# A change to a kernel

A Trainium2 kernel in raw Bass. Each change is traced through the code before it is run; then its result is given, and at the end why.

## The inputs

From the reference program:

~~~python
kernel_name = 'mk_conv_seq_d2_conv_nchw32_r4_f5168c'
~~~

The reference program's inputs, by name, type and shape:

~~~text
x: float32 [16, 32, 32, 32]
L0_conv_w1: float32 [32, 32, 3, 3]
L0_conv_b1: float32 [32]
L0_conv_w2: float32 [32, 64, 3, 3]
L0_conv_b2: float32 [32]
L0_conv_w3: float32 [32, 96, 3, 3]
L0_conv_b3: float32 [32]
L0_conv_w4: float32 [32, 128, 3, 3]
L0_conv_b4: float32 [32]
L0_conv_w5: float32 [32, 160, 3, 3]
L0_conv_b5: float32 [32]
L0_conv_w6: float32 [32, 160, 3, 3]
L0_conv_b6: float32 [32]
L0_conv_H: float32 [32, 32]
L1_conv_w1: float32 [192, 32, 1, 1]
L1_conv_w2: float32 [192, 1, 3, 3]
L1_conv_w3: float32 [32, 192, 1, 1]
~~~

## The kernel

This version passes the check below. Parts that the changes do not touch are left out, as marked.

~~~python
import numpy as np
import concourse.bass as bass
from concourse import mybir
from contextlib import ExitStack
F32 = mybir.dt.float32
F32R = mybir.dt.float32r
F16 = mybir.dt.float16
BF16 = mybir.dt.bfloat16
ALU = mybir.AluOpType
ACT = mybir.ActivationFunctionType
AX = mybir.AxisListType
B, C, S = 16, 32, 32
PX = S * S
NP = 128
PAIRS = B // 2
BATCH = 4
NB = B // BATCH
PLANES = 192
NG = PLANES // C
NT = NG * NB
QMAX = 7.0
SMALL = 1e-8
MAGIC = 12582912.0
IN_BF16 = MAGIC + 0x4340
ZERO = 192.0
HALF = 512
GRANT = 4
MADE = 12
ROWS = 8
RUN = 2 * S
PITCH = RUN + 8
DSZ = ROWS * PITCH
HALO = PITCH
OWN_T, OWN_T2, HALO_M2, HALO_P4 = 0, 32, 64, 96
PH = S // 2
FS = PH + 1
FIELD = FS * FS
CUT = 386
SLOT = 3 * CUT
# ... lines 40 to 42 left out
WX = W3 + NG * 16
W2 = WX + NG * 9
MIX = 9 * C
def by_rows(pixels):
    return pixels.rearrange("p (a l b) -> p a b l", l=S, b=2)
def fields_phase(keep, batch, m, q):
    pi, pl = q // 2, q % 2
    two = keep.fields[32 * q:32 * q + 32, batch, FIELD * m:FIELD * (m + 2)]
    return two.rearrange("p (m l i) -> p m l i", m=2, i=FS)[:, :, pl:pl + PH, pi:pi + PH]
def values_phase(keep, batch, m, q):
    return keep.values[32 * q:32 * q + 32, batch, m:m + 2]
def dense_block(nc, block, semaphore, x_res, x_pads, x_mix, w_conv, bias, w_mix, h_cols, h_rows, b6, w_int, ident_in, keep):
    with ExitStack() as ctx:
        def sb(name, shape, dt=F32):
            return ctx.enter_context(nc.sbuf_tensor(name, shape, dt))
        sem = semaphore
        NM = 6
        ALONE = (2, 5)
# ... lines 61 to 72 left out
        D = [[sb(f"D{f}{u}", [NP, 2, ROWS, PITCH], F32R) for u in range(2)] for f in range(4)]
        r = [sb(f"r{u}", [64, 8, 2, S]) for u in range(2)]
        part = [sb(f"part{u}", [64, 8, 2, S]) for u in range(2)]
        F = [sb(f"F{u}", [NP, 2, HALF]) for u in range(2)]
        F_hl = [sb(f"F_hl{u}", [NP, 2, 2, HALF], F32R) for u in range(2)]
        X4 = [sb(f"X4{u}", [96, 2, HALF], F32R) for u in range(2)]
        Y = sb("Y", [NP, 2, 8, MIX])
# ... lines 80 to 83 left out
        sums_ps = ctx.enter_context(nc.psum_tensor("sums_ps", [NP, 4, HALF], F32))
        mix_ps = ctx.enter_context(nc.psum_tensor("mix_ps", [NP, 4, HALF], F32))
# ... lines 86 to 109 left out
        int_in, id_in, stat_ready, stat_turned = sem("int_in"), sem("id_in"), sem("stat_ready"), sem("stat_turned")
        top_ready, spread, chain = sem("top_ready"), sem("spread"), sem("chain")
        scales_ready = sem("scales_ready")
        def steps(eng, step):
# ... lines 114 to 121 left out
        def own(f, u, h):
            return D[f][u][0:64, h, :, 4:4 + RUN].rearrange("p a (l b) -> p a b l", b=2)
        def conv_sums(s, u):
            return (mix_ps if is_first(s) else sums_ps)[:, 2 * u:2 * u + 2]
        def own_sum(s, u, f):
            return conv_sums(s, u)[64:NP, (f - 1) // 2, :]
        def side_sums(s, u, f):
            if f == 4:
                return conv_sums(s, u)[:, 0, :]
            return sums_ps[:, 2 * u + 1, :] if is_first(s) else mix_ps[:, u, :]
        def banks(p, u):
            return sums_ps if not u and is_before_last(p) else mix_ps
        def is_first(s):
            return isinstance(s, int) and s == 0
        def has_finish(s):
            return not (isinstance(s, int) and s < 2)
        def is_second(s):
            return isinstance(s, int) and s == 1
        def is_last(s):
            return isinstance(s, int) and s == PAIRS
        def is_before_last(s):
            return isinstance(s, int) and s == PAIRS - 1
        def mixed(p, u):
            at = 0 if is_before_last(p) else PX // 4 * u
            return banks(p, u)[0:96, :, at:at + PX // 4] if is_before_last(p) else mix_ps[0:96, :, at:at + PX // 4]
        def no_next(s):
            return isinstance(s, int) and s >= PAIRS - 1
        @block.sync
        def _(sp):
            def load_x(s, p):
                for u in range(2):
                    sp.dma_start(x_own[p][u][:].rearrange("c a n -> c (a n)"),
                                 x_pads[s * 2 + u]).then_inc(x_in[p][u], 16)
# ... lines 155 to 162 left out
            def gather_x(s, u):
                if not is_first(s):
                    sp.wait_ge(f_lo[u], s)
                sp.dma_start(F[u][0:32].rearrange("p h n -> p (h n)"), x_mix[s * 2 + u]).then_inc(f0_in[u], 16)
# ... lines 167 to 269 left out
            def high_2(s, u):
                act.wait_ge(added[u], s * 2 + 1)
                nc.scalar.activation(own(2, u, 0), part[u][:], ACT.Relu).then_inc(high2_done[u], 1)
            def halo_2(s):
                act.wait_ge(own_ready[0], s * 3 + 2)
                flat = D[2][0][:].bitcast(F32).rearrange("p h a n -> p h (a n)")
                act.dma_start(flat[HALO_P4:HALO_P4 + 32, :, 0:DSZ - HALO],
                              flat[OWN_T:OWN_T + 32, :, HALO:DSZ]).then_inc(halo_in[2][0], 16)
            def high_f(s, u):
                act.wait_ge(f0_in[u], s * 16 + 16)
                act.wait_ge(f_in[u], s * 64 + 64)
                act.wait_ge(f2_in[u], s * 32 + 32)
                if not is_first(s):
                    act.wait_ge(y_done, (s - 1) * 16 + 8 * (u + 1))
                nc.scalar.activation(F_hl[u][:, 0], F[u][:], ACT.Relu).then_inc(f_hi[u], 1)
# ... lines 285 to 292 left out
            def copy_4(u):
                for h in range(2):
                    k = slice(32 * h, 32 * h + 32)
                    last = nc.scalar.activation(X4[u][64:96, h], part[u][k].rearrange("p a b l -> p (a b l)"),
                                                ACT.Relu)
                last.then_inc(x4_copied[u], 1)
            def take_mix(p, u, groups=range(8)):
                n = p * 2 + u
                act.wait_ge(s1_done, p + GRANT)
                for g in groups:
                    act.wait_ge(y_done, n * 8 + g + 1)
                    nc.scalar.activation(Y[:, u, g], banks(p, u)[:, g % 4, 0:MIX], ACT.Copy).then_inc(y_out, 1)
# ... lines 305 to 312 left out
            def high_w(n):
                act.wait_ge(w_in[n], 16)
                nc.scalar.activation(w_hl[:, 0, n].rearrange("p d m -> p (d m)"), w_raw[:, n, :],
                                     ACT.Copy).then_inc(w_hi, 1)
            def high_mix():
                act.wait_ge(mix_in, 16)
                nc.scalar.activation(mix_hl[:, 0], mix_raw[:, 0], ACT.Copy).then_inc(w_hi, 1)
                nc.scalar.activation(mix4_hl[:], mix_raw[0:96, 1], ACT.Copy).then_inc(w_hi, 1)
# ... lines 321 to 376 left out
        def _(dve):
# ... lines 378 to 387 left out
            def split_2(s, u):
                dve.wait_ge(high2_done[u], s + 1)
                for b in range(2):
                    last = nc.vector.scalar_tensor_tensor(
                        out=own(2, u, 1)[:, :, b, :], in0=part[u][:, :, b, :], scalar=0.0,
                        in1=own(2, u, 0)[:, :, b, :].bitcast(F32), op0=ALU.max, op1=ALU.subtract)
                last.then_inc(own_ready[u], 1)
            def add_first(s, f, u):
                dve.wait_ge(part_out[u], s * 2 + f // 2)
                dve.wait_ge(conv_done[u], s * 3 + (1 if f == 2 else 3))
                nc.vector.tensor_tensor(out=part[u][:], in0=by_rows(side_sums(s, u, f))[64:NP], in1=part[u][:],
                                        op=ALU.add).then_inc(part_added[u], 1)
            def add_second(s, f, u):
                dve.wait_ge(part_added[u], s * 2 + f // 2)
                nc.vector.tensor_tensor(out=part[u][:], in0=by_rows(side_sums(s, u, f))[0:64], in1=part[u][:],
                                        op=ALU.add).then_inc(added[u], 1)
            def add_parts(s, f, u):
                add_first(s, f, u)
                add_second(s, f, u)
            def low_x(s, odd, u):
                dve.wait_ge(x_hi[u], s + 1)
                nc.vector.tensor_tensor(
                    out=D[0][u][:, 1], in0=x_own[odd][u][:],
                    in1=D[0][u][:, 0].bitcast(F32), op=ALU.subtract).then_inc(x_split[u], 1)
            def low_f(s, u):
                dve.wait_ge(f_hi[u], s + 1)
                nc.vector.scalar_tensor_tensor(out=F_hl[u][:, 1], in0=F[u][:], scalar=0.0,
                                               in1=F_hl[u][:, 0].bitcast(F32), op0=ALU.max,
                                               op1=ALU.subtract).then_inc(f_lo[u], 1)
# ... lines 417 to 424 left out
            def turn_s1(p, u):
                n = p * 2 + u
                dve.wait_ge(s1_done, p + (1 + GRANT + (u if is_before_last(p) else 0)))
                dve.wait_ge(s3_done, n + (GRANT - 1))
                nc.vector.transpose(
                    Zt[:, u, :].rearrange("p (o l) -> p o l", l=S),
                    mixed(p, u).rearrange("p j (g o) -> p o g j", o=C)).then_inc(zt_done, 1)
            def turn_back(p, u):
                dve.wait_ge(s3_done, p * 2 + u + (1 + GRANT))
                nc.vector.transpose(
                    St[:, u].rearrange("p (l i) -> p l i", i=C),
                    banks(p, u)[:, 2 + u, 0:PX // 4].rearrange("p (o l) -> p l o", o=C)).then_inc(st_done, 1)
# ... lines 437 to 451 left out
            def largest(p, odd, batch):
                dve.wait_ge(sum_done, p * 2 + 2)
                m = 2 * (1 - odd)
                nc.vector.tensor_reduce(keep.mx[:, bass.ts(p, 1)], keep.values[:, batch, m:m + 2],
                                        AX.XYZ, ALU.max, apply_absolute_value=True).then_inc(mx_done, 1)
            def largest_last(u):
                dve.wait_ge(sum_done, 2 * PAIRS - 1 + u)
                nc.vector.tensor_reduce(keep.mx[:, PAIRS - 1 + u:PAIRS + u], keep.values[:, NB - 1, 2 + u],
                                        AX.XY, ALU.max, apply_absolute_value=True).then_inc(mx_done, 1)
            def into_fields(odd, batch):
                m = 2 * (1 - odd)
                for q in range(4):
                    nc.vector.tensor_copy(fields_phase(keep, batch, m, q), values_phase(keep, batch, m, q))
            done = [0]
            def link(ins):
                done[0] += 1
                ins.then_inc(chain, 1)
                dve.wait_ge(chain, done[0])
            def weight_peaks():
                w = w_raw[:].rearrange("p n m -> p (n m)")
                dve.wait_ge(int_in, 16)
                nc.vector.tensor_reduce(stat[:, 0:1], w[:, 0:W1], AX.X, ALU.max, apply_absolute_value=True)
                nc.vector.tensor_reduce(stat[:, 1:2], w[:, WX:W2], AX.X, ALU.max, apply_absolute_value=True)
                nc.vector.tensor_reduce(stat[:, 2:3], w[:, W1:W3], AX.X, ALU.max, apply_absolute_value=True)\
                    .then_inc(stat_ready, 1)
            def top_weights():
                dve.wait_ge(stat_turned, 1)
                dve.wait_ge(id_in, 16)
                link(nc.vector.tensor_reduce(top[:], sums_ps[0:3, 1, 0:NP], AX.X, ALU.max))
                nc.vector.tensor_scalar(top_d[:], ident[0:3, 0:3], top[:], None, ALU.mult).then_inc(top_ready, 1)
            def weight_scales():
                dve.wait_ge(spread, 1)
                link(nc.vector.tensor_scalar(keep.w_scale[:], sums_ps[:, 3, HALF - 3:HALF], 1.0 / QMAX, SMALL,
                                             ALU.mult, ALU.max))
                nc.vector.reciprocal(inv[:], keep.w_scale[:]).then_inc(scales_ready, 1)
                dve.wait_ge(scales_ready, 1)
            def quantise_weights():
                w = w_raw[:].rearrange("p n m -> p (n m)")
                for n, (a, b) in enumerate(((0, W1), (W3, W2), (W1, W3))):
                    last = nc.vector.tensor_scalar(w[:, a:b], w[:, a:b], inv[:, n:n + 1], MAGIC,
                                                   ALU.mult, ALU.add)
                link(last)
                link(nc.vector.tensor_scalar(keep.w_q[:], w[:, 0:W2], MAGIC, None, ALU.subtract))
            def sum_weights():
                w_q = keep.w_q
                link(nc.vector.tensor_reduce(w2_sum[:], w_q[:, WX:W2].rearrange("p (g t) -> p g t", t=9),
                                             AX.X, ALU.add))
                nc.vector.tensor_scalar(keep.w2_bias[:], w2_sum[:], -ZERO, None, ALU.mult)
# ... lines 500 to 530 left out
            def low_mix():
                dve.wait_ge(w_hi, NM + 2)
                nc.vector.tensor_tensor(out=mix_hl[:, 1], in0=mix_raw[:, 0], in1=mix_hl[:, 0].bitcast(F32),
                                        op=ALU.subtract).then_inc(w_ready, 1)
                nc.vector.tensor_tensor(out=mix4_hl[64:96], in0=mix_raw[64:96, 1],
                                        in1=mix4_hl[64:96].bitcast(F32), op=ALU.subtract).then_inc(w_ready, 1)
# ... lines 537 to 618 left out
        def _(pe):
# ... lines 620 to 629 left out
            def weights(s, n):
                if is_first(s):
                    pe.wait_ge(w_ready, n)
            def turn_peaks():
                pe.wait_ge(id_in, 16)
                pe.wait_ge(stat_ready, 1)
                pe.wait_ge(added[0], 1)
                nc.tensor.transpose(sums_ps[0:3, 1, 0:NP], stat[:], ident[:]).then_inc(stat_turned, 1)
            def spread_weights():
                pe.wait_ge(top_ready, 1)
                pe.wait_ge(added[1], 1)
                nc.tensor.matmul(sums_ps[:, 3, HALF - 3:HALF], ones[0:3, :], top_d[:], start=True, stop=True)\
                    .then_inc(spread, 1)
            def transform_ready():
                pe.wait_ge(h_in, 32)
                pe.wait_ge(w_ready, NM + 2)
            def conv0(s, u):
                pe.wait_ge(x_split[u], s + 1)
                if not is_first(s) and not is_second(s):
                    pe.wait_ge(added[u], s * 2)
                weights(s, 1)
                conv(s, u, 0, 0, 0, True).then_inc(conv0_done[u], 1)
# ... lines 652 to 665 left out
            def conv0_on(s, u):
                weights(s, 2)
                conv(s, u, 0, 1, 1, True).then_inc(x_used[u], 1)
# ... lines 669 to 676 left out
            def conv1_alone(s, u):
                pe.wait_ge(halo_in[1][u], (s + 1) * 32)
                if not is_first(s):
                    pe.wait_ge(y_out, (s - 1) * 16 + (5 + u))
                conv_alone(s, u, 2, 2)
            def conv1(s, u):
                weights(s, 4)
                conv(s, u, 1, 3, 1, False)
            def conv2(s, u):
                pe.wait_ge(halo_in[2][u], (s + 1) * 32)
                weights(s, 5)
                conv(s, u, 2, 4, 1, False).then_inc(conv_done[u], 1)
            def conv3(s, u):
                pe.wait_ge(halo_in[3][u], (s + 1) * 32)
                conv_alone(s, u, 4, 5)
            def mix_ready(p, u):
                pe.wait_ge(f_lo[u], p + 1)
                if banks(p, u) is not sums_ps:
                    for done in (zt_done, st_done) if u else (zt_done,):
                        pe.wait_ge(done, p * 2 + GRANT)
            def mix_x4_ready(p, u):
                pe.wait_ge(x4_lo[u], p + 1)
                pe.wait_ge(x4_copied[u], p + 1)
# ... lines 700 to 709 left out
            def mix_x4(p, u, g):
                nc.tensor.matmul(banks(p, u)[:, g % 4, 0:MIX], X4[u][:, g // 4, NP * (g % 4):NP * (g % 4) + NP],
                                 mix4_hl[:], start=False, stop=True, skip_group_check=True).then_inc(y_done, 1)
# ... lines 713 to 722 left out
            def stage1(p, *us):
# ... lines 724 to 726 left out
                for d in range(3):
                    for j in range(4):
                        k = slice(32 * j, 32 * j + 32)
                        for dy in range(3):
                            at = 96 * d + 32 * dy
                            y = Y[k, us[0]:us[-1] + 1, :, at:at + 32].rearrange("k u g o -> k (u g) o")
                            last = nc.tensor.matmul(out[32 * dy:32 * dy + 32, j, 0:PX // 4 * len(us)], hc[k, d], y,
                                                    start=d == 0, stop=d == 2, skip_group_check=True)
                last.then_inc(s1_done, 1)
            def stage3(p, u):
                pe.wait_ge(zt_done, p * 2 + (u + 1 + GRANT))
                zt = Zt[:, u, :].rearrange("p (o q l) -> p q o l", q=4, o=C)
                for q in range(4):
                    last = nc.tensor.matmul(banks(p, u)[32 * q:32 * q + 32, 2 + u, 0:PX // 4], hr[:], zt[:, q],
                                            start=True, stop=True, skip_group_check=True)
                last.then_inc(s3_done, 1)
            def idle(count):
                for _ in range(count):
                    nc.tensor.matmul(sums_ps[:, 0], keep.w_q[:, 0:NP], keep.minus_zero[:], start=True, stop=True,
                                     skip_group_check=True)
# ... lines 747 to 774 left out
                    pe.wait_ge(st_done, p * 2 + (1 + GRANT))
                    idle(5)
                    stage3(p, 1)
                    idle(2)
                    pe.wait_ge(st_done, p * 2 + (2 + GRANT))
                    idle(5)
                    pe.wait_ge(sum_done, p * 2 + 2)
                    idle(1)
                    return
                if is_first(s):
                    conv0_first(0)
                    conv0_first(1)
                    conv0_on(0, 0)
                    conv0_on(0, 1)
                    conv1_alone(0, 0)
                    conv1_alone(0, 1)
                else:
                    if is_second(s):
                        conv0_on(1, 0)
                        pe.wait_ge(scales_ready, 1)
                        conv0_on(1, 1)
                        transform_ready()
                        for u in range(2):
                            pe.wait_ge(added[u], 2)
                    else:
                        conv0(s, 0)
                        conv0_on(s, 0)
                        conv0(s, 1)
                        conv0_on(s, 1)
                    mix(p, 0, 4 if is_second(s) else 0)
                    conv1_alone(s, 0)
                    conv1_alone(s, 1)
                conv1(s, 0)
                conv1(s, 1)
                if has_finish(s):
                    pe.wait_ge(y_out, p * 16 + 8)
                    stage3(p - 1, 0)
                    stage3(p - 1, 1)
                conv2(s, 0)
                conv2(s, 1)
                if is_first(s):
                    conv0(1, 0)
                    turn_peaks()
                    conv0(1, 1)
                    spread_weights()
                if dct:
                    mix(p, 1)
                conv3(s, 0)
                conv3(s, 1)
                if dct:
                    stage1(p, 0, 1)
            pe.wait_ge(ones_set, 1)
            for _ in range(8):
                nc.tensor.matmul(mix_ps[:, 3, 0:NP], ones[:], ones[:], start=True, stop=True)
            steps(pe, step)
def quantised_block(nc, block, semaphore, out, keep):
    w_q, fields, ident, ones = keep.w_q, keep.fields, keep.ident, keep.ones
    minus_zero, zero_pt, c2_most, w3_swap, diag = (
        keep.minus_zero, keep.zero_pt, keep.c2_most, keep.w3_swap, keep.diag)
    with ExitStack() as ctx:
        def sb(name, shape, dt=F32):
            return ctx.enter_context(nc.sbuf_tensor("q_" + name, shape, dt))
        def sem(name):
            return semaphore("q_" + name)
        stat = sb("stat", [NP, 3])
        top = sb("top", [1, 3])
        sc = sb("sc", [NP, 3, 5])
        last_scale = sb("last_scale", [NP, 1])
        w1_bias = sb("w1_bias", [NP, NG])
        xq = sb("xq", [NP, NB, SLOT])
        x_low = xq[:].bitcast(BF16).rearrange("p b (n k) -> p (b n) k", k=2)[:, :, 0]
        I = sb("I", [NP, NG, NB, SLOT], F16)
        by_tile = I[:].rearrange("p g b (k n) -> p (g b k n)", n=CUT).rearrange("p (t n) -> p t n", n=2 * CUT)
        x_cuts = xq[:].rearrange("p b (k n) -> p (b k) n", n=CUT)
        f_cuts = fields[:].rearrange("p b (k n) -> p (b k) n", n=CUT)
        Iq = I[:].bitcast(BF16)
        c1_peak = sb("c1_peak", [NP, len(C1_DVE) + 1])
        c1_most = sb("c1_most", [NP, 2, 2 * CUT], F16)
        c2_peak = sb("c2_peak", [NP, 3])
        q2 = sb("q2", [NP, 2, NB, SLOT], BF16)
        res = sb("res", [NP, 2, BATCH * PH * PH])
        ps = ctx.enter_context(nc.psum_tensor("ps", [NP, 8, HALF], F32))
        turned_ps, spread_ps = ps[:, 6], ps[:, 7]
        chain = sem("chain")
        stat_ready, turned, top_ready, spread = sem("stat_ready"), sem("turned"), sem("top_ready"), sem("spread")
        scale_ready, scaled, inverse = sem("scale_ready"), sem("scaled"), sem("inverse")
        xq_ready, xq_act = sem("xq_ready"), sem("xq_act")
        w1_summed, w1_bias_ready = sem("w1_summed"), sem("w1_bias_ready")
        c1_folded, c2_folded = sem("c1_folded"), sem("c2_folded")
        c2_last, c2_last_dve, c2_relu = sem("c2_last"), sem("c2_last_dve"), sem("c2_relu")
        c2_half = sem("c2_half")
        c1_done, c1_out, c1_out_dve = sem("c1_done"), sem("c1_out"), sem("c1_out_dve")
        q2_first, q2_ready = sem("q2_first"), sem("q2_ready")
        c2_done, c2_out = sem("c2_done"), sem("c2_out")
        q3_ready, q3_act = sem("q3_ready"), sem("q3_act")
        scale_read = sem("scale_read")
        c3_done, c3_out = sem("c3_done"), sem("c3_out")
        stored = [[sem(f"stored{n}{h}") for h in range(2)] for n in range(2)]
        @block.sync
        def _(sp):
            for b in range(NB):
                for n, (h, cols) in enumerate(c3_pieces(b)):
                    sp.wait_ge(c3_out, 2 * b + n + 1)
                    at = slice(HALF * h + cols.start, HALF * h + cols.stop)
                    sp.dma_start(out[b, :, at], res[:, b % 2, at]).then_inc(stored[b % 2][h], 16)
            for n in range(2):
                for h in range(2):
                    sp.wait_ge(stored[n][h], 16 * (NB // 2 + (n == h == 1)))
        @block.scalar
        def _(act):
            act.sem_inc(c2_out, GRANT)
            act.wait_ge(keep.made, MADE)
            act.wait_ge(keep.last_fields, 1)
            act.wait_ge(scale_ready, 1)
            nc.scalar.activation(xq[:, NB - 1, :], fields[:, NB - 1], ACT.Identity,
                                 bias=keep.magic[:], scale=sc[:, 0, 3:4]).then_inc(xq_act, 1)
            act.wait_ge(w1_bias_ready, 1)
            for n in C1_ACT:
                act.wait_ge(c1_done, n + 1)
                if n in C1_OFFSET:
                    nc.scalar.activation(c1_tile(by_tile, n), c1_slot(ps, n), ACT.Relu).then_inc(c1_out, 1)
                else:
                    nc.scalar.activation(c1_tile(by_tile, n), c1_slot(ps, n), ACT.Relu,
                                         bias=w1_bias[:, n // 6:n // 6 + 1]).then_inc(c1_out, 1)
            act.wait_ge(scale_ready, 2)
            with act.Fori(0, NG - 1) as g:
                for b in range(NB):
                    act.wait_ge(c2_done, g * NB + (b + 1))
                    nc.scalar.activation(I[:, g, b, 0:PX], ps[:, 2 * b:2 * b + 2].rearrange("p k n -> p (k n)"),
                                         ACT.Relu, bias=keep.w2_bias[:, bass.ts(g, 1)]).then_inc(c2_out, 1)
            for b in (0, 2):
                act.wait_ge(c2_done, (NG - 1) * NB + (b + 1))
                for h in range(2):
                    at = slice(HALF * h, HALF * h + HALF)
                    nc.scalar.activation(I[:, NG - 1, b, at], ps[:, 2 * b + h], ACT.Relu,
                                         bias=keep.w2_bias[:, NG - 1:NG]).then_inc(c2_last, 1)
                act.wait_ge(c2_last_dve, b // 2 + 1)
                nc.scalar.activation(I[:, NG - 1, b + 1, 0:PX], I[:, NG - 1, b + 1, 0:PX], ACT.Relu).then_inc(c2_relu, 1)
            act.wait_ge(c2_relu, 2)
            act.wait_ge(scale_ready, 3)
            for b in range(NB):
                mine = slice(5 if b == 0 else 4, NG)
                nc.scalar.activation(Iq[:, mine, b, 0:PX], I[:, mine, b, 0:PX], ACT.Identity, bias=zero_pt[:],
                                     scale=sc[:, 2, 3:4]).then_inc(q3_act, 1)
        @block.vector
        def _(dve):
            dve.sem_inc(c2_folded, GRANT)
            done = [0]
            def link(ins):
                done[0] += 1
                ins.then_inc(chain, 1)
                dve.wait_ge(chain, done[0])
            def rescale(n, between=None):
                v = sc[:, n]
                if n:
                    dve.wait_ge(scaled, n)
                    link(nc.vector.tensor_tensor(out=v[:, 0:1], in0=sc[:, n - 1, 2:3],
                                                 in1=keep.w_scale[:, n - 1:n], op=ALU.mult))
                dve.wait_ge(turned, n + 1)
                nc.vector.tensor_reduce(top[0:1, n:n + 1], turned_ps[0:1, 0:NP], AX.X, ALU.max)\
                    .then_inc(top_ready, 1)
                if between:
                    between()
                dve.wait_ge(spread, n + 1)
                if n:
                    link(nc.vector.tensor_scalar(v[:, 1:2], spread_ps[:, 0:1], v[:, 0:1], SMALL * QMAX,
                                                 ALU.mult, ALU.max))
                    nc.vector.reciprocal(v[:, 4:5], v[:, 1:2]).then_inc(inverse, 1)
                    nc.vector.tensor_scalar(v[:, 2:3], v[:, 1:2], 1.0 / QMAX, None, ALU.mult).then_inc(scaled, 1)
                    dve.wait_ge(inverse, n)
                    nc.vector.scalar_tensor_tensor(out=v[:, 3:4], in0=v[:, 4:5], scalar=QMAX, in1=v[:, 0:1],
                                                   op0=ALU.mult, op1=ALU.mult).then_inc(scale_ready, 1)
                else:
                    nc.vector.tensor_scalar(v[:, 2:3], spread_ps[:, 0:1], 1.0 / QMAX, SMALL,
                                            ALU.mult, ALU.max).then_inc(scaled, 1)
                    dve.wait_ge(scaled, 1)
                    nc.vector.reciprocal(v[:, 3:4], v[:, 2:3]).then_inc(scale_ready, 1)
                dve.wait_ge(scale_ready, n + 1)
            def keep_w1_bias():
                dve.wait_ge(w1_summed, 1)
                nc.vector.tensor_copy(w1_bias[:], ps[:, 5, 0:NG]).then_inc(w1_bias_ready, 1)
            dve.wait_ge(keep.made, MADE)
            dve.wait_ge(keep.mx_done, GRANT + PAIRS + 1)
            nc.vector.tensor_reduce(stat[:, 0:1], keep.mx[:], AX.X, ALU.max).then_inc(stat_ready, 1)
            rescale(0, between=keep_w1_bias)
            for cuts in (slice(0, 2), slice(2, 6), slice(6, 9)):
                nc.vector.tensor_scalar(x_cuts[:, cuts], f_cuts[:, cuts], sc[:, 0, 3:4], IN_BF16,
                                        ALU.mult, ALU.add).then_inc(xq_ready, 1)
            def fold_pair(i):
                dve.wait_ge(c1_out, 2 * i + 2)
                if i == 1:
                    nc.vector.tensor_tensor(out=c1_most[:], in0=c1_pair(by_tile, 0), in1=c1_pair(by_tile, 1),
                                            op=ALU.max).then_inc(c1_folded, 1)
                else:
                    dve.wait_ge(c1_folded, i - 1)
                    nc.vector.tensor_tensor(out=c1_most[:], in0=c1_most[:], in1=c1_pair(by_tile, i),
                                            op=ALU.max).then_inc(c1_folded, 1)
            since = 1
            for m, n in enumerate(C1_DVE):
                until = sum(pair[1] < n - 2 for pair in C1_PAIRS)
                for i in range(since, until):
                    fold_pair(i)
                since = max(since, until)
                dve.wait_ge(c1_done, n + 1)
                nc.vector.tensor_scalar(c1_tile(by_tile, n), c1_slot(ps, n), 0.0, 0.0, ALU.max, ALU.max,
                                        accum_out=c1_peak[:, m:m + 1]).then_inc(c1_out_dve, 1)
            for i in range(since, len(C1_PAIRS)):
                fold_pair(i)
            for n in range(2):
                dve.wait_ge(c1_out, len(C1_ACT) - 1 + n)
                dve.wait_ge(c1_folded, len(C1_PAIRS) - 1)
                nc.vector.tensor_tensor(out=c1_most[:, n], in0=c1_most[:, n],
                                        in1=by_tile[:, C1_ACT[n - 2]], op=ALU.max).then_inc(c1_folded, 1)
            dve.wait_ge(c1_out_dve, len(C1_DVE))
            dve.wait_ge(c1_folded, len(C1_PAIRS) + 1)
            link(nc.vector.tensor_tensor(out=c1_most[:, 0], in0=c1_most[:, 0], in1=c1_most[:, 1], op=ALU.max))
            link(nc.vector.tensor_tensor(out=c1_most[:, 1, 0:CUT], in0=c1_most[:, 0, 0:CUT],
                                         in1=c1_most[:, 0, CUT:2 * CUT], op=ALU.max))
            link(nc.vector.tensor_reduce(c1_peak[:, len(C1_DVE):], c1_most[:, 1, 0:CUT], AX.X, ALU.max))
            nc.vector.tensor_reduce(stat[:, 1:2], c1_peak[:], AX.X, ALU.max).then_inc(stat_ready, 1)
            rescale(1)
            def quantise_halves():
                two = 2 * FIELD
                for at, ready in ((slice(0, two), q2_first), (slice(two, SLOT), q2_ready)):
                    for b in range(2):
                        nc.vector.tensor_scalar(q2[:, 0, b, at], I[:, 0, b, at], sc[:, 1, 3:4], ZERO,
                                                ALU.mult, ALU.add).then_inc(ready, 1)
            def quantise(g, par, batches=range(NB)):
                for b in batches:
                    nc.vector.tensor_scalar(q2[:, par, b], I[:, g, b, :], sc[:, 1, 3:4], ZERO,
                                            ALU.mult, ALU.add).then_inc(q2_ready, 1)
            def peaks(g):
                for b in range(NB):
                    dve.wait_ge(c2_out, g * NB + (b + 1 + GRANT))
                    dve.wait_ge(c2_folded, g * NB + (b - 1 + GRANT))
                    most = c2_most[:, b % 2]
                    nc.vector.tensor_tensor(out=most, in0=most, in1=I[:, g, b, 0:PX],
                                            op=ALU.max).then_inc(c2_folded, 1)
            def last_peaks(g):
                for b in range(NB):
                    dve.wait_ge(c2_out, g * NB + (b + 1 + GRANT))
                    dve.wait_ge(c2_folded, g * NB + ((b - 1 if b < 2 else b) + GRANT))
                    most = c2_most[:, b % 2 if b < 2 else 0]
                    nc.vector.tensor_tensor(out=most, in0=most, in1=I[:, g, b, 0:PX],
                                            op=ALU.max).then_inc(c2_folded, 1)
                    if b == 1:
                        dve.wait_ge(c2_folded, g * NB + (2 + GRANT))
                        link(nc.vector.tensor_tensor(out=c2_most[:, 0], in0=c2_most[:, 0], in1=c2_most[:, 1],
                                                     op=ALU.max))
            def take_last(b):
                dve.wait_ge(c2_done, (NG - 1) * NB + (b + 1))
                nc.vector.tensor_scalar(I[:, NG - 1, b, 0:PX], ps[:, 2 * b:2 * b + 2].rearrange("p k n -> p (k n)"),
                                        keep.w2_bias[:, NG - 1:NG], 0.0, ALU.add, ALU.max,
                                        accum_out=c2_peak[:, b // 2:b // 2 + 1]).then_inc(c2_last_dve, 1)
            def fold_first():
                dve.wait_ge(c2_last, 2)
                dve.wait_ge(c2_folded, (NG - 1) * NB + GRANT)
                link(nc.vector.tensor_tensor(out=c2_most[:, 0], in0=c2_most[:, 0], in1=I[:, NG - 1, 0, 0:PX],
                                             op=ALU.max))
                link(nc.vector.tensor_tensor(out=c2_most[:, 1, 0:HALF], in0=c2_most[:, 0, 0:HALF],
                                             in1=c2_most[:, 0, HALF:PX], op=ALU.max))
            def fold_third():
                most = c2_most[:, 1, 0:HALF]
                for h in range(2):
                    dve.wait_ge(c2_last, 3 + h)
                    link(nc.vector.tensor_tensor(out=most, in0=most,
                                                 in1=I[:, NG - 1, 2, HALF * h:HALF * h + HALF], op=ALU.max))
                link(nc.vector.tensor_tensor(out=c2_most[:, 0, 0:HALF // 2], in0=most[:, 0:HALF // 2],
                                             in1=most[:, HALF // 2:HALF], op=ALU.max))
                link(nc.vector.tensor_reduce(c2_peak[:, 2:3], c2_most[:, 0, 0:HALF // 2], AX.X, ALU.max))
            quantise_halves()
            quantise(0, 0, range(2, NB))
            quantise(1, 1)
            with dve.Fori(0, NG // 2 - 1) as k:
                for par in range(2):
                    peaks(k * 2 + par)
                    quantise(k * 2 + (par + 2), par)
            last_peaks(NG - 2)
            take_last(1)
            fold_first()
            take_last(3)
            fold_third()
            dve.wait_ge(c2_last_dve, 2)
            nc.vector.tensor_reduce(stat[:, 2:3], c2_peak[:], AX.X, ALU.max).then_inc(stat_ready, 1)
            rescale(2)
            def add_result(b):
                for n, (h, cols) in enumerate(c3_pieces(b)):
                    if b >= 2:
                        dve.wait_ge(stored[b % 2][h], 16)
                    dve.wait_ge(c3_done, 2 * b + n + 1)
                    at = slice(HALF * h + cols.start, HALF * h + cols.stop)
                    nc.vector.scalar_tensor_tensor(
                        out=res[:, b % 2, at], in0=c3_home(ps, b, n), scalar=last_scale[:],
                        in1=keep.values[:, b].rearrange("p m l i -> p (m l i)")[:, at],
                        op0=ALU.mult, op1=ALU.add).then_inc(c3_out, 1)
            for b in range(NB):
                for mine in (slice(0, 2), slice(2, 5)) if b == 0 else (slice(0, 4),):
                    nc.vector.tensor_scalar(Iq[:, mine, b, 0:PX], I[:, mine, b, 0:PX], sc[:, 2, 3:4], ZERO,
                                            ALU.mult, ALU.add).then_inc(q3_ready, 1)
                if b == 0:
                    dve.wait_ge(scaled, 3)
                    nc.vector.tensor_tensor(out=last_scale[:], in0=sc[:, 2, 2:3], in1=keep.w_scale[:, 2:3],
                                            op=ALU.mult).then_inc(scale_read, 1)
                    dve.wait_ge(scale_read, 1)
                if b:
                    add_result(b - 1)
            add_result(NB - 1)
        @block.tensor
        def _(pe):
            def spread_stat(n, between=None):
                pe.wait_ge(stat_ready, n + 1)
                nc.tensor.transpose(turned_ps[0:1, 0:NP], stat[:, n:n + 1], ident[:]).then_inc(turned, 1)
                if between:
                    between()
                pe.wait_ge(top_ready, n + 1)
                nc.tensor.matmul(spread_ps[:, 0:1], ones[0:1, :], top[0:1, n:n + 1],
                                 start=True, stop=True).then_inc(spread, 1)
            def keep_busy(count, bank=5):
                for _ in range(count):
                    nc.tensor.matmul(ps[:, bank], w_q[:, 0:NP], w_q[:, 0:HALF], start=True, stop=True)
            def sum_w1():
                for g in range(NG):
                    last = nc.tensor.matmul(ps[:, 5, g:g + 1], w_q[:, NP * g:NP * g + NP], minus_zero[:, 0:1],
                                            start=True, stop=True)
                last.then_inc(w1_summed, 1)
            pe.wait_ge(keep.made, MADE)
            spread_stat(0, between=sum_w1)
            pe.wait_ge(w1_bias_ready, 1)
            def offset(n):
                for h in range(2):
                    nc.tensor.matmul(c1_slot(ps, n)[:, h], w_q[:, NP * (n // 6):NP * (n // 6) + NP],
                                     minus_zero[:, 0:CUT], start=True, stop=False, skip_group_check=True)
            for n in C1_AHEAD:
                offset(n)
            for n in range(C1_TILES):
                if n >= 4:
                    mine, out_by = (C1_DVE, c1_out_dve) if n - 4 in C1_DVE else (C1_ACT, c1_out)
                    pe.wait_ge(out_by, mine.index(n - 4) + 1)
                if n < 6:
                    pe.wait_ge(xq_ready, (1, 2, 2, 3, 3, 3)[n])
                if n == 4:
                    pe.wait_ge(xq_act, 1)
                if n in C1_OFFSET and n not in C1_AHEAD:
                    offset(n)
                for h in range(2):
                    at = CUT * (2 * (n % 6) + h)
                    last = nc.tensor.matmul(c1_slot(ps, n)[:, h], w_q[:, NP * (n // 6):NP * (n // 6) + NP],
                                            x_low[:, at:at + CUT], start=n not in C1_OFFSET, stop=True,
                                            skip_group_check=True)
                last.then_inc(c1_done, 1)
            pe.wait_ge(c1_out_dve, len(C1_DVE))
            for last in range(2, -1, -1):
                pe.wait_ge(c1_out, len(C1_ACT) - last)
                keep_busy(2, 1)
            pe.wait_ge(c1_folded, len(C1_PAIRS) + 1)
            keep_busy(2)
            for links in range(LINKS + 1, LINKS + 4):
                pe.wait_ge(chain, links)
                keep_busy(1)
            spread_stat(1, between=lambda: keep_busy(2))
            pe.wait_ge(inverse, 1)
            keep_busy(1)
            pe.wait_ge(scale_ready, 2)
            keep_busy(2)
            def c2_pair(g, two):
                par, sets = g % 2, (g * NB + two) // 2
                if g or two:
                    pe.wait_ge(q2_ready, g * NB + two + 2)
                else:
                    pe.wait_ge(q2_first, 2)
                if g:
                    pe.wait_ge(c2_out, (g - 1) * NB + two + 2 + GRANT)
                for n, quarter in enumerate(zip(*(c2_tile(row, col) for row in range(2) for col in range(2)))):
                    if g == two == 0 and any(tile[3] for tile in quarter):
                        pe.wait_ge(q2_ready, 2)
                    if n in C2_TURNS:
                        pe.wait_ge(c2_half, sets * 8 + C2_TURNS[n])
                    for row, col, b, h, pi, u, v, first, final in quarter:
                        rows = slice(64 * row, 64 * row + 64)
                        field = q2[rows, par, two + b, 2 * h * FIELD:2 * (h + 1) * FIELD]\
                            .rearrange("p (m l i) -> p m l i", m=2, i=FS)
                        at = 4 * (2 * u + v) + 2 * pi
                        last = nc.tensor.matmul(
                            ps[64 * col:64 * col + 64, 2 * (two + b) + h],
                            diag[rows, g, at:at + 2].rearrange("p q c -> p (q c)"),
                            field[:, :, u:u + PH, v:v + PH], start=first and row == b,
                            stop=final and row != b, skip_group_check=True)
                        if final and row == b:
                            last.then_inc(c2_half, 1)
                last.then_inc(c2_done, 2)
            for g in range(NG):
                for two in range(0, NB, 2):
                    c2_pair(g, two)
            def zero_points(*banks):
                for bank in banks:
                    nc.tensor.matmul(ps[:, bank], keep.w3_sum[:], minus_zero[:], start=True, stop=False,
                                     skip_group_check=True)
            pe.wait_ge(c2_last, 2)
            pe.wait_ge(c2_last_dve, 1)
            keep_busy(1, 0)
            zero_points(0, 1, 2, 3)
            pe.wait_ge(c2_last, 3)
            keep_busy(2, 4)
            pe.wait_ge(c2_last, 4)
            keep_busy(2, 4)
            pe.wait_ge(c2_last_dve, 2)
            keep_busy(2, 4)
            pe.wait_ge(chain, C2_LINKS)
            keep_busy(2, 4)
            spread_stat(2, between=lambda: zero_points(4, 5))
            pe.wait_ge(inverse, 2)
            keep_busy(1, 6)
            pe.wait_ge(scale_ready, 3)
            keep_busy(3, 6)
            zero_points(6, 7)
            for b in range(NB):
                pe.wait_ge(q3_ready, b + 2 if b else 1)
                if b:
                    pe.wait_ge(q3_act, b + 1)
                for n, (h, cols) in enumerate(c3_pieces(b)):
                    bank = c3_home(ps, b, n)
                    if n == 2:
                        pe.wait_ge(c3_out, 1)
                        nc.tensor.matmul(bank, keep.w3_sum[:], minus_zero[:, cols], start=True, stop=False,
                                         skip_group_check=True)
                    for g in range(NG):
                        if b == n == 0 and g == 2:
                            pe.wait_ge(q3_ready, 2)
                        if b == n == 0 and g == 5:
                            pe.wait_ge(q3_act, 1)
                        w3 = w3_swap[:, g] if b % 2 else w_q[:, W1 + NP * g:W1 + NP * g + NP]
                        last = nc.tensor.matmul(bank, w3,
                                                Iq[:, g, b, HALF * h + cols.start:HALF * h + cols.stop], start=False,
                                                stop=g == NG - 1, skip_group_check=True)
                    last.then_inc(c3_done, 1)
def c2_tile(row, col):
    for b, h in ((0, 0), (0, 1), (1, 0), (1, 1)) if row == 0 else ((1, 0), (1, 1), (0, 0), (0, 1)):
        pi = col ^ b
        taps = [(u, v) for u in range(2) for v in ((row,) if row == pi else (0, 1))]
        for n, (u, v) in enumerate(taps):
            yield row, col, b, h, pi, u, v, n == 0, n == len(taps) - 1
C2_TURNS = {4: 2, 8: 6, 10: 8}
LINKS = 0
C2_LINKS = LINKS + 10
C1_TILES = 6 * NG
C1_DVE = [3, 7, 11, 16, 20, 25, 29, 32]
C1_ACT = [n for n in range(C1_TILES) if n not in C1_DVE]
C1_PAIRS = list(zip(C1_ACT[0:-2:2], C1_ACT[1:-2:2]))
C1_OFFSET = C1_DVE + [0, 1, 2, 5, 8, 10, 13, 15, 18, 21, 23, 26, 28, 31, 33, 35]
C1_AHEAD = [0, 1, 2]
def c3_pieces(b):
    whole = slice(0, HALF)
    return [(0, whole), (1, whole)] if b < NB - 1 else [(0, whole), (1, slice(0, HALF // 2)), (1, slice(HALF // 2, HALF))]
def c3_home(ps, b, n):
    return ps[:, 0, 0:HALF // 2] if n == 2 else ps[:, 2 * b + n, c3_pieces(b)[n][1]]
def c1_slot(ps, n):
    return ps[:, 2 * (n % 4):2 * (n % 4) + 2, 0:CUT]
def c1_tile(by_tile, n):
    return by_tile[:, n].rearrange("p (k i) -> p k i", k=2)
def c1_pair(by_tile, i):
    a, b = C1_PAIRS[i]
    return by_tile[:, a:b + 1:b - a]
class Kept:
    pass
def program(nc, x_res, x_pads, x_mix, w_conv, bias, w_mix, h_cols, h_rows, b6, w_int, ident, out):
    keep = Kept()
    with ExitStack() as ctx:
        def sb(name, shape, dt=F32):
            return ctx.enter_context(nc.sbuf_tensor(name, shape, dt))
        keep.fields = sb("fields", [NP, NB, SLOT])
        keep.values = sb("values", [NP, NB, BATCH, PH, PH])
        keep.mx = sb("mx", [NP, PAIRS + 1])
        keep.ident, keep.ones = sb("ident", [NP, NP]), sb("ones", [NP, NP])
        keep.magic = sb("magic", [NP, 1])
        keep.blocks = sb("blocks", [NP, C], BF16)
        keep.minus_zero, keep.zero_pt = sb("minus_zero", [NP, HALF], BF16), sb("zero_pt", [NP, 1])
        keep.c2_most = sb("c2_most", [NP, 2, PX], F16)
        keep.w3_swap = sb("w3_swap", [NP, NG, NP], BF16)
        keep.diag = sb("diag", [NP, NG, 16, C], BF16)
        keep.w2_bias = sb("w2_bias", [NP, NG])
        keep.w3_sum = sb("w3_sum", [NP, NP], BF16)
        keep.w_scale = sb("w_scale", [NP, 3])
        keep.w_q = sb("w_q", [NP, W2], BF16)
        def semaphore(name):
            return ctx.enter_context(nc.semaphore(name))
        keep.made, keep.last_fields, keep.mx_done = semaphore("made"), semaphore("last_fields"), semaphore("mx_done")
        block = ctx.enter_context(nc.Block())
        dense_block(nc, block, semaphore, x_res, x_pads, x_mix, w_conv, bias, w_mix, h_cols, h_rows, b6, w_int, ident, keep)
        quantised_block(nc, block, semaphore, out, keep)
def lay_out(a):
    f = {n: np.asarray(v) for n, v in a.items()}
    groups = ((0, (1, 2)), (0, (3, 4)), (1, (0, 2)), (1, (3, 4)), (2, (3, 4)), (3, (0, 4)))
    w_conv = np.zeros((4, C, len(groups), 3, 2, 2, C), np.float32)
    for n, (feature, convs) in enumerate(groups):
        for h, conv in enumerate(convs):
            if conv:
                w = f[f"L0_conv_w{conv}"][:, C * feature:C * feature + C]
                for q, u in enumerate((0, 1, -1, 2)):
                    for j in range(2):
                        if 0 <= u - j + 1 <= 2:
                            w_conv[q, :, n, :, h, j, :] = w[:, :, u - j + 1, :].transpose(1, 2, 0)
    x_pads = np.zeros((B, 4, C, ROWS, 2, S + 4), np.float32)
    for q, u in enumerate((0, 2, -2, 4)):
        for a, b in np.ndindex(8, 2):
            if 0 <= 4 * a + b + u < S:
                x_pads[:, q, :, a, b, 2:2 + S] = f["x"][:, :, 4 * a + b + u]
    x_pads = x_pads.transpose(0, 1, 2, 3, 5, 4)
    bias = np.stack([np.tile(f[f"L0_conv_b{n}"], 4) for n in range(1, 5)], 1)
    w6 = f["L0_conv_w6"].transpose(1, 3, 2, 0).reshape(5, C, MIX)
    w_mix = np.zeros((NP, 2, MIX), np.float32)
    w_mix[:, 0] = w6[0:4].reshape(NP, MIX)
    w_mix[0:96, 1] = np.tile(w6[4], (3, 1))
    x_mix = f["x"].reshape(B, C, 8, 2, 2, S).transpose(0, 1, 3, 2, 4, 5)
    H = f["L0_conv_H"]
    order = np.arange(S).reshape(2, PH // 2, 2).transpose(0, 2, 1).reshape(S)
    h_cols = np.zeros((4, S, 3, S), np.float32)
    h_rows = np.zeros((3, S, S), np.float32)
    for d in range(3):
        lo, hi = max(0, 1 - d), min(S, S + 1 - d)
        h_rows[d, :, lo:hi] = H.T[:, lo + d - 1:hi + d - 1]
    h_cols[:] = h_rows.transpose(1, 0, 2)[:, :, order]
    j = np.arange(S).reshape(8, 2, 2).transpose(1, 0, 2).reshape(S)
    h_rows = h_rows[:, j].reshape(3, S, PH, 2).transpose(0, 1, 3, 2)
    b6 = np.tile(f["L0_conv_b6"], 4)[:, None]
    w1 = np.zeros((BATCH, C, NG, BATCH, C), np.float32)
    w3 = np.zeros((BATCH, C, NG, BATCH, C), np.float32)
    for m in range(BATCH):
        w1[m, :, :, m, :] = f["L1_conv_w1"].reshape(NG, C, C).transpose(2, 0, 1)
        w3[m, :, :, m, :] = f["L1_conv_w3"].reshape(C, NG, C).transpose(2, 1, 0)
    w2 = np.tile(f["L1_conv_w2"].reshape(NG, C, 9).transpose(1, 0, 2).reshape(C, NG * 9), (4, 1))
    w_x = np.zeros((2, 2, C, NG, 2, 2, 2, 2), np.float32)
    taps = f["L1_conv_w2"].reshape(NG, C, 3, 3)
    for pl, pi, u, v, oa, ob in np.ndindex(2, 2, 2, 2, 2, 2):
        dl, di = 2 * u - pl - oa, 2 * v - pi - ob
        if abs(dl) < 2 and abs(di) < 2:
            w_x[pl, pi, :, :, u, v, oa, ob] = taps[:, :, di + 1, dl + 1].T
    w_x = w_x.transpose(1, 0, 2, 3, 4, 5, 7, 6)
    x_res = f["x"].reshape(PAIRS, 2, C, PH, 2, 2, PH // 2, 2).transpose(0, 5, 7, 2, 1, 6, 4, 3)
    w_int = np.concatenate([w1.reshape(NP, -1), w3.reshape(NP, -1), w_x.reshape(NP, -1), w2], 1)
    return {
        "x_res": x_res.reshape(PAIRS, NP, 2 * PX // 4), "x_pads": x_pads.reshape(B, NP, DSZ), "w_conv": w_conv.reshape(NP, 6, 3 * NP), "bias": bias,
        "x_mix": x_mix.reshape(B, C, PX), "w_mix": w_mix.reshape(NP, 2 * MIX), "h_cols": h_cols.reshape(NP, 3 * S), "h_rows": h_rows.reshape(96, S),
        "b6": b6, "w_int": w_int,
        "ident": np.eye(NP, dtype=np.float32),
    }
def kernel(**inputs):
    import concourse.bacc as bacc
    from concourse.bass_utils import run_bass_kernel_spmd
    nc = bacc.Bacc("TRN2", target_bir_lowering=False, num_devices=1)
    arrays, args = {}, {}
    for name, a in lay_out(inputs).items():
        arrays[f"in_{name}"] = np.ascontiguousarray(a)
        args[name] = nc.dram_tensor(f"in_{name}", a.shape, F32, kind="ExternalInput").ap()
    out = nc.dram_tensor("out_0", (NB, NP, BATCH * PH * PH), F32, kind="ExternalOutput").ap()
    program(nc, **args, out=out)
    r = run_bass_kernel_spmd(nc, [arrays], core_ids=[0])
    got = np.asarray(r.results[0]["out_0"]).reshape(NB, 2, 2, C, BATCH, PH, PH)
    return np.ascontiguousarray(got.transpose(0, 4, 3, 6, 1, 5, 2)).reshape(B, C, S, S)
~~~

## The check

Each version is built for the chip and then run in the instruction-level simulator with its race detector on. The run must end, and the outputs must be finite and agree with the reference within bounds. A version can fail by a data race, a semaphore race, a deadlock, NaN or inf, wrong values, a read of memory that it has not written, or a refusal by the build. The simulator fills memory that was never written with NaN and refuses most reads of bytes that still belong to an earlier tile.

## Change 1, to the kernel above

~~~diff
--- before.py
+++ after.py
@@ -972,24 +972,26 @@
             since = 1
             for m, n in enumerate(C1_DVE):
                 until = sum(pair[1] < n - 2 for pair in C1_PAIRS)
+                if n == C1_TILES - 1:
+                    until = len(C1_PAIRS)
                 for i in range(since, until):
                     fold_pair(i)
                 since = max(since, until)
+                if n == C1_TILES - 1:
+                    dve.wait_ge(c1_folded, len(C1_PAIRS) - 1)
+                    link(nc.vector.tensor_tensor(out=c1_most[:, 0], in0=c1_most[:, 0], in1=c1_most[:, 1], op=ALU.max))
+                    link(nc.vector.tensor_tensor(out=c1_most[:, 1, 0:CUT], in0=c1_most[:, 0, 0:CUT],
+                                                 in1=c1_most[:, 0, CUT:2 * CUT], op=ALU.max))
                 dve.wait_ge(c1_done, n + 1)
                 nc.vector.tensor_scalar(c1_tile(by_tile, n), c1_slot(ps, n), 0.0, 0.0, ALU.max, ALU.max,
                                         accum_out=c1_peak[:, m:m + 1]).then_inc(c1_out_dve, 1)
-            for i in range(since, len(C1_PAIRS)):
-                fold_pair(i)
-            for n in range(2):
-                dve.wait_ge(c1_out, len(C1_ACT) - 1 + n)
-                dve.wait_ge(c1_folded, len(C1_PAIRS) - 1)
-                nc.vector.tensor_tensor(out=c1_most[:, n], in0=c1_most[:, n],
-                                        in1=by_tile[:, C1_ACT[n - 2]], op=ALU.max).then_inc(c1_folded, 1)
+            final = by_tile[:, C1_ACT[-1]]
+            dve.wait_ge(c1_out, len(C1_ACT))
+            link(nc.vector.tensor_tensor(out=c1_most[:, 0, 0:CUT], in0=final[:, 0:CUT], in1=final[:, CUT:2 * CUT],
+                                         op=ALU.max))
+            link(nc.vector.tensor_tensor(out=c1_most[:, 1, 0:CUT], in0=c1_most[:, 1, 0:CUT],
+                                         in1=c1_most[:, 0, 0:CUT], op=ALU.max))
             dve.wait_ge(c1_out_dve, len(C1_DVE))
-            dve.wait_ge(c1_folded, len(C1_PAIRS) + 1)
-            link(nc.vector.tensor_tensor(out=c1_most[:, 0], in0=c1_most[:, 0], in1=c1_most[:, 1], op=ALU.max))
-            link(nc.vector.tensor_tensor(out=c1_most[:, 1, 0:CUT], in0=c1_most[:, 0, 0:CUT],
-                                         in1=c1_most[:, 0, CUT:2 * CUT], op=ALU.max))
             link(nc.vector.tensor_reduce(c1_peak[:, len(C1_DVE):], c1_most[:, 1, 0:CUT], AX.X, ALU.max))
             nc.vector.tensor_reduce(stat[:, 1:2], c1_peak[:], AX.X, ALU.max).then_inc(stat_ready, 1)
             rescale(1)
@@ -1122,13 +1124,14 @@
                                             x_low[:, at:at + CUT], start=n not in C1_OFFSET, stop=True,
                                             skip_group_check=True)
                 last.then_inc(c1_done, 1)
+            pe.wait_ge(c1_out, len(C1_ACT) - 1)
+            keep_busy(3, 1)
+            pe.wait_ge(chain, LINKS + 2)
+            keep_busy(3, 1)
             pe.wait_ge(c1_out_dve, len(C1_DVE))
-            for last in range(2, -1, -1):
-                pe.wait_ge(c1_out, len(C1_ACT) - last)
-                keep_busy(2, 1)
-            pe.wait_ge(c1_folded, len(C1_PAIRS) + 1)
-            keep_busy(2)
-            for links in range(LINKS + 1, LINKS + 4):
+            keep_busy(2, 1)
+            pe.wait_ge(c1_out, len(C1_ACT))
+            for links in range(LINKS + 3, C1_LINKS + 1):
                 pe.wait_ge(chain, links)
                 keep_busy(1)
             spread_stat(1, between=lambda: keep_busy(2))
@@ -1215,12 +1218,13 @@
             yield row, col, b, h, pi, u, v, n == 0, n == len(taps) - 1
 C2_TURNS = {4: 2, 8: 6, 10: 8}
 LINKS = 0
-C2_LINKS = LINKS + 10
+C1_LINKS = LINKS + 5
+C2_LINKS = C1_LINKS + 7
 C1_TILES = 6 * NG
-C1_DVE = [3, 7, 11, 16, 20, 25, 29, 32]
+C1_DVE = [3, 8, 13, 18, 23, 28, 35]
 C1_ACT = [n for n in range(C1_TILES) if n not in C1_DVE]
-C1_PAIRS = list(zip(C1_ACT[0:-2:2], C1_ACT[1:-2:2]))
-C1_OFFSET = C1_DVE + [0, 1, 2, 5, 8, 10, 13, 15, 18, 21, 23, 26, 28, 31, 33, 35]
+C1_PAIRS = list(zip(C1_ACT[0:-1:2], C1_ACT[1:-1:2]))
+C1_OFFSET = C1_DVE + [0, 1, 2, 5, 7, 10, 12, 15, 17, 20, 22, 25, 27, 30, 32, 34]
 C1_AHEAD = [0, 1, 2]
 def c3_pieces(b):
     whole = slice(0, HALF)
~~~

### Trace

1. The diff, hunk by hunk.
 - DVE stage-1 loop: for `n == C1_TILES - 1`, `until = len(C1_PAIRS)`, a wait on `c1_folded`, then two linked maxima over `c1_most`, before tile 35's `tensor_scalar`.
 - DVE after the loop: the leftover folds, the two-tile loop and its `c1_folded` waits go. `final = by_tile[:, C1_ACT[-1]]` and two linked maxima come in, with `c1_out >= len(C1_ACT)`.
 - PE after the tile loop: new waits on `c1_out`, `chain`, `c1_out_dve`, with `keep_busy` in banks 1 and 5.
 - Constants: `C1_LINKS`, `C2_LINKS`, `C1_DVE`, `C1_PAIRS`, `C1_OFFSET`.

2. The lists first. `C1_TILES` = 36. `C1_DVE` = 3, 8, 13, 18, 23, 28, 35 has 7 entries, so `C1_ACT` has 29: indices 0 to 7 are tiles 0, 1, 2, 4, 5, 6, 7, 9, index 26 is 32, index 27 is 33 and index 28 is 34. `C1_ACT[0:-1:2]` and `C1_ACT[1:-1:2]` have 14 entries each. The 14 pairs run (0,1), (2,4), (5,6), (7,9) … (27,29), (30,31), (32,33). Pair members differ by 1 or 2, so `by_tile[:, a:b + 1:b - a]` yields exactly two tiles, the shape of `c1_most`. Only tile 34 is left over, and `final` names it.

3. Are bias and accumulation flags still paired? Every DVE tile is in `C1_OFFSET` through `C1_DVE +`. The sixteen others (0, 1, 2, 5, 7, 10, 12, 15, 17, 20, 22, 25, 27, 30, 32, 34) are all ACT tiles. For an offset tile PE issues `offset(n)` with `start=True`, and the data matmul follows with `start=False`; ACT then uses no bias. For the rest, `start=n not in C1_OFFSET` is True and ACT adds `w1_bias`. No tile gets the bias twice or not at all.

4. Is a PSUM slot refilled too early? Tile n uses banks 2*(n%4) and the next. PE waits for tile n-4's reader: tile 12 waits `c1_out_dve >= 2` (tile 8 is index 1), tile 32 waits `c1_out_dve >= 6` (tile 28 is index 5), and tile 35 waits for tile 31 on `c1_out`. From tile 4 on `offset(n)` follows that wait; for tiles 0 to 2 it is issued after `w1_bias_ready`. That wait protects the read of bank 5. Each counter is raised by one engine only, in its program order, so index+1 names the tile.

5. DVE loop by hand, `since = 1`.
 - n=3: pairs with second member below 1: none, no fold.
 - n=8: below 6: 2 pairs; `fold_pair(1)` waits `c1_out >= 4`, covering tiles 0, 1, 2, 4, and writes `c1_most` first.
 - n=13: below 11: 4; folds 2 and 3, the last waiting `c1_out >= 8`, tile 9.
 - n=18, 23, 28: until = 6, 8, 10.
 - n=35: until is forced to 14; folds 10 to 13, the last waiting `c1_out >= 28`, tile 33.
 `fold_pair(i)` waits `c1_folded >= i - 1`, and fold i raises it to i, so each read of `c1_most` follows the previous write.

6. Can the folds ahead of tile 35 deadlock? Tile 33 needs tile 29 from ACT. Tile 32 needs tile 28 from DVE, whose `tensor_scalar` stands earlier in the DVE stream. Tiles 34 and 35 need 30 and 31, both ACT. PE reaches tile 35 without anything DVE issues after those folds, and ACT's 29 evacuations do not need DVE's tile 35. The cycle does not exist.

7. Are the two early maxima ordered? `dve.wait_ge(c1_folded, len(C1_PAIRS) - 1)` is 13, reached by fold 13. The first `link` max writes `c1_most[:, 0]` and raises `chain` to 1 with a wait; the second writes `c1_most[:, 1, 0:CUT]`, chain 2. The Trainium skill's VectorE page warns that its drain does not make a read-after-write safe on the same engine; these waits are the semaphore that page calls for.

8. Tile 35: `wait_ge(c1_done, 36)`, then `tensor_scalar` reads banks 6 and 7 and writes `c1_peak[:, 6:7]`. `c1_peak` has `len(C1_DVE) + 1` = 8 columns.

9. The tail. `c1_out >= 29` covers tile 34's write by ACT. The next max puts the two 386-column halves of `final` into `c1_most[:, 0, 0:CUT]`; its earlier reader completed at chain 2. That makes chain 3; folding it into `c1_most[:, 1, 0:CUT]` makes chain 4. These are fp16 SBUF operands of equal shape, legal on VectorE. `c1_out_dve >= 7` covers columns 0 to 6, the linked reduce writes column 7 (chain 5), then `stat[:, 1:2]` reads all eight. Coverage: 28 paired tiles, tile 34, and seven by accumulator make 36. Could a maximum be lost by overwriting `c1_most[:, 0]`? Its content is already in `c1_most[:, 1]` from chain 1 and 2, so nothing is dropped.

10. PE after the loop. `c1_out >= 28` means tile 33 and therefore tile 32 have been read. `keep_busy(3, 1)` writes bank 1, the second bank of slot 0, whose last tile is 32; tile 28, DVE's tile in that slot, was waited for before 32. Does ACT or DVE meet it there? ACT may still read tile 34 in banks 4 and 5, and DVE tile 35 in banks 6 and 7: different banks, so the PSUM page's collision rule is not met.

11. The removed PE waits: `c1_out_dve >= 8` and `c1_folded >= 14`. Bank 5, the default of `keep_busy(1)`, is slot 2, last held by tile 34. It is first written after `pe.wait_ge(c1_out, len(C1_ACT))`, that is 29. `spread_stat(1)` writes bank 6 only after `stat_ready`, which DVE raises behind its `c1_out_dve` wait, so tile 35's read of banks 6 and 7 is over. The removed fold wait guarded no PE access.

12. `chain` values: PE waits 2, then 3, 4, 5 (`C1_LINKS + 1` = 6 exclusive). DVE reaches 5 without anything PE issues after those waits. `chain >= 2` comes before tile 35's reading, and PE has already issued that tile, so nothing circles. Then `rescale(1)` has two links (7), `last_peaks` one (8), `fold_first` two (10), `fold_third`'s loop two (12). `C2_LINKS` = 5 + 7 = 12, the same point as the former 10 with three links. Every increment of `chain` is waited for by DVE before the next, so no other increment can meet these waits.

13. Later readers. `quantise_halves` reads `I[:, 0]` and `quantise` further groups after both full counts (29 and 7) were waited for on DVE. ACT's second-stage overwrite of `I` waits on `c2_done`, which descends from those quantisations and so from the end of the `c1_most` folds. `c2_pair` writes bank 7 after `scale_ready >= 2`, past the reading of `spread_ps`.

14. Weighing: dense-block helpers are partly left out, but the diff does not touch them. The riskiest new access is `keep_busy(3, 1)` in bank 1 while tiles 34 and 35 are still being read; `pe.wait_ge(c1_out, len(C1_ACT) - 1)` together with the slot arithmetic closes it. Next is the reuse of `c1_most[:, 0, 0:CUT]`, closed by the second `link`. No fault was found, so the version is expected to pass.

Verdict before the run: it passes the check (chance of passing: 94 in 100).

### Result

The version passed the check. It also gave the right result on a Trainium2 chip.

## Why change 1 passed

A near version failed with a data race:

~~~text
PsumBankConflict: PSUM bank conflict (core 0): PE WRITE(ps) and the earlier Activation READ(ps) both use PSUM bank 5, partitions 0-31, and nothing orders them: the earlier instruction is Activation instruction #358 and engine PE is only synchronized with Activation instructions through #357.
Prior Instruction I-3792 : ACT Activation wait:S[q_c1_done]>=35 out=[dt.float16@q_I_set+26248:[[27792, 128], [1, 772]]] in=[dt.float32@ps_set+2048:[[4096, 128], [512, 2], [1, 386]], 0, 1, 0] func=ActivationFunctionType.Relu  update:S[q_c1_out]++1
[cut]
~~~

From that version to this one:

~~~diff
--- before.py
+++ after.py
@@ -1130,5 +1130,6 @@
             keep_busy(3, 1)
             pe.wait_ge(c1_out_dve, len(C1_DVE))
-            keep_busy(2)
+            keep_busy(2, 1)
+            pe.wait_ge(c1_out, len(C1_ACT))
             for links in range(LINKS + 3, C1_LINKS + 1):
                 pe.wait_ge(chain, links)
~~~

The weakest place is bank 5. Tile 34 uses slot 34 % 4 = 2, banks 4 and 5, and ACT reads them last. `keep_busy` writes bank 5 by default. The earlier `pe.wait_ge(c1_out, len(C1_ACT) - 1)` is 28 and covers only up to tile 33. What keeps it right is `keep_busy(2, 1)`, which stays in bank 1, followed by `pe.wait_ge(c1_out, len(C1_ACT))`, 29, ahead of the first `keep_busy(1)`.

In the near version `keep_busy(2)` stood there and the wait for 29 was missing. The message names Activation instruction #358: `wait:S[q_c1_done]>=35` makes it tile 34, and offset 2048 with `[512, 2]` is banks 4 and 5. PE was "only synchronized with Activation instructions through #357", which fits the wait for 28. The PE instruction is not named; it is likely the first matmul of `keep_busy(2)`. `c1_out_dve` counts DVE's tiles and says nothing of ACT's tile 34.

The deciding rule is in the message and in the Trainium skill's PSUM page: two engines on one bank and quadrant need an order. Before the change, the loop ending at `len(C1_ACT)` stood ahead of the bank 5 write.

The trace in hindsight. The forecast was right. Step 11 decided it: bank 5 was last held by tile 34 and is first written after 29. Step 14 ranks bank 1 as the riskiest, while the near run failed in bank 5.

Step 11 is false in "The removed PE waits: `c1_out_dve >= 8`": that wait stays, now with 7; removed are `c1_folded >= 14` and the loop's `c1_out` waits for 26, 27 and 28. Step 1 is false in "new waits on `c1_out`, `chain`, `c1_out_dve`": the last is an unchanged line.

The recounted pairs (14), folds (13) and chain values (5 and 12) hold. The pass settles the doubts about deadlock and the moved maxima. No step rested on a left-out line.

To carry over. When filler matmuls are moved ahead of the last evacuations of a rotating set of PSUM slots, match each filler's bank with the tile that last held it, and check that the wait before it counts that tile's reader on the engine that does the reading.
